# A change to a kernel

A Trainium2 kernel in raw Bass. Each change is traced through the code before it is run; then its result is given, and at the end why.

## The kernel

This version passes the check below.

~~~python
from contextlib import ExitStack
import concourse.bass as bass
from concourse import mybir
F32 = mybir.dt.float32
F32R = mybir.dt.float32r
BF16 = mybir.dt.bfloat16
I32 = mybir.dt.int32
ALU = mybir.AluOpType
ACT = mybir.ActivationFunctionType
BATCH, FIELDS, DIM, MAPS = 512, 39, 16, 128
DENSE, HID1, HID2 = 16, 512, 256
H1, H2 = HID1 // 128, HID2 // 128
TILE = 128
TILES = BATCH // TILE
SHIFTS = FIELDS // 2 + 1
PER_PASS = 3
ROWS = PER_PASS * FIELDS
PASSES = -(-SHIFTS // PER_PASS)
LAST_ROWS = (SHIFTS - PER_PASS * (PASSES - 1)) * FIELDS
UNITS = 4
UNIT_B = TILE // UNITS
UNIT = UNIT_B * DIM
PART_D = 8
CHUNK = 128 // DIM
UNIT_CHUNKS = UNIT_B // CHUNK
AUG = FIELDS + 1
SMALL_BLOCKS = 10
SMALL_COLS = SMALL_BLOCKS * DIM
PER_BANK = 512 // SMALL_COLS
PICK_BANKS = 6
PICKS = 27
PICKED = 4
ALL = tuple(range(PASSES))
SPLIT = ((1, 3, 4, 6), ALL, ALL, ALL)
ROUND_LAG, REMAINDER_LAG, LAG = 1, 2, 4
BUFFERS = LAG + 1
PREPARE_AT = (17, 16, 16)
ROTATED_UNITS = 4
SUM_GROUP = 3
FINISH_AT = (14, 14, 21)
TURNED = 3
def by_dma(t, u):
    return t * UNITS + u >= ROTATED_UNITS
def prepare_steps(t):
    first = [[("split", 0, i, 0)] for i in range(4)] if t == 0 else []
    return first + [[("split", t, i, 1)] for i in range(4)] + [[]] + [[("parts", t, g, 0) for g in range(DIM // PART_D)]] + [[("left", t, 0, 0)]] * by_dma(t, 0)
def chunk_steps(t, u):
    own = range(u * UNIT_CHUNKS, (u + 1) * UNIT_CHUNKS)
    stages = ("turn", "spread", "gram")
    return [[]] + [[(kind, t, c - n, 0) for n, kind in enumerate(stages) if c - n in own]
                   for c in range(own[0], own[-1] + len(stages))]
def finish_steps(t):
    return ([[("sum", t, m, 0)] for m in range(0, FIELDS, SUM_GROUP)]
            + [[("hidden", t, k, 0)] for k in range(H1 + H2)] + [[("y", t, 0, 0)]])
def schedule():
    steps = sum(prepare_steps(0), []) + [("fold", 0, 0, 0)]
    passes = [(t, u, k) for t in range(TILES) for u in range(UNITS) for k in range(PASSES)]
    prepare, chunks, finish = [], [], []
    at = 0
    while at < len(passes) + LAG or chunks or finish:
        t, i = divmod(at, UNITS * PASSES)
        if t + 1 < TILES and i == PREPARE_AT[t]:
            prepare = prepare_steps(t + 1)
        if 0 < t < TILES and i == FINISH_AT[t - 1]:
            finish = finish_steps(t - 1)
        if t < TILES and i == 0:
            steps += sum(prepare, [])
            prepare = []
        if at < len(passes):
            t, u, k = passes[at]
            if by_dma(t, u + 1) and u + 1 < UNITS and k == 0:
                steps.append(("left", t, u + 1, 0))
            if not by_dma(t, u):
                steps += [("left", t, u, 0)] * (k == 0) + [("rotate", t, u, k)]
            steps.append(("multiply", t, u, k))
        for work in (prepare, finish, chunks):
            if work:
                steps += work.pop(0)
        for kind, lag in (("round", ROUND_LAG), ("remainder", REMAINDER_LAG)):
            if lag <= at < len(passes) + lag:
                t, u, k = passes[at - lag]
                if k in SPLIT[t]:
                    steps.append((kind, t, u, k))
        if LAG <= at < len(passes) + LAG:
            t, u, k = passes[at - LAG]
            steps.append(("contract", t, u, k))
            if k == PASSES - 1:
                chunks += chunk_steps(t, u)
        at += 1
    return steps + sum(finish_steps(TILES - 1), [])
STEPS = schedule()
def picked_tables(n_small):
    return [n_small, min(n_small, PICKS - n_small)] + [0] * (TILES - 2)
class Fills:
    def __init__(self, banks):
        self.banks, self.number, self.of, self.before, self.last = banks, {}, {}, {}, {}
    def add(self, step, bank):
        self.before[step] = self.last.get(bank)
        self.last[bank] = self.number[step] = len(self.number)
        self.of[step] = self.banks[bank]
    def up_to(self, step):
        return self.number[step] + 1
def build(nc, ids, tables, small, pick_ids, lane_block, W0_pairs, W0_mirror, W1, dense_t, W_top1, b_top1, W_top2, b_top2, W_top3,
          rotations, eye, same_row, out):
    n_small = small.shape[1] // SMALL_COLS
    n_picked = picked_tables(n_small)
    picks = [(t, f) for t in range(2) for f in range(n_picked[t])]
    groups = [slice(a, min(a + PER_BANK, len(picks))) for a in range(0, len(picks), PER_BANK)]
    def runs(n):
        return sum(len({t for t, _ in picks[g]}) for g in groups[:n])
    ctx = ExitStack()
    with ctx:
        def sb(name, shape, dt=F32):
            return ctx.enter_context(nc.sbuf_tensor(name, shape, dt))
        def banks(name, n):
            return [ctx.enter_context(nc.psum_tensor(f"{name}{i}", [128, 512], F32)) for i in range(n)]
        def sem(name):
            return ctx.enter_context(nc.semaphore(name))
        ids_sb = sb("ids_sb", [TILE, TILES, FIELDS], I32)
        rot_f32 = sb("rot_f32", [ROWS, (1 + PASSES) * ROWS])
        rot = sb("rot", [ROWS, 1 + PASSES, ROWS], BF16)
        eye_sb = sb("eye_sb", [128, 128])
        eye_bf = sb("eye_bf", [128, 128], BF16)
        same_sb = sb("same_sb", [128, CHUNK])
        pair_w = sb("pair_w", [ROWS, PASSES, MAPS])
        mirror_w = sb("mirror_w", [ROWS, PASSES, MAPS])
        pair_hi = sb("pair_hi", [ROWS, PASSES, MAPS], F32R)
        pair_lo = sb("pair_lo", [ROWS, PASSES, MAPS], F32R)
        w1_sb = sb("w1_sb", [MAPS, FIELDS, MAPS])
        wt1 = sb("wt1", [128, 2, HID1])
        wt1_dense = sb("wt1_dense", [DENSE, HID1])
        wt2 = sb("wt2", [128, H1, HID2])
        wt3 = sb("wt3", [128, H2])
        bt1 = sb("bt1", [128, H1])
        bt2 = sb("bt2", [128, H2])
        dense_sb = sb("dense_sb", [DENSE, BATCH])
        emb = [sb(f"emb{i}", [TILE, FIELDS, DIM]) for i in range(2)]
        rest = sb("rest", [TILE, FIELDS, DIM])
        parts = sb("parts", [TILE, DIM, ROWS], BF16)
        parts_t = [sb(f"parts_t{i}", [ROWS, TILE, DIM], BF16) for i in range(2)]
        left = sb("left", [ROWS, TILE * DIM])
        right = [sb(f"right{i}", [ROWS, PASSES, UNIT]) for i in range(2)]
        prod = [sb(f"prod{i}", [ROWS, UNIT]) for i in range(BUFFERS)]
        prod_hi = [sb(f"prod_hi{i}", [ROWS, UNIT], F32R) for i in range(BUFFERS)]
        prod_lo = [sb(f"prod_lo{i}", [ROWS, UNIT], F32R) for i in range(BUFFERS)]
        x1 = sb("x1", [MAPS, TILE * DIM])
        turned = [sb(f"turned{i}", [128, MAPS + FIELDS]) for i in range(TURNED)]
        blocks = [sb(f"blocks{i}", [128, CHUNK, AUG]) for i in range(TURNED)]
        gram_flat = [sb(f"gram{i}", [MAPS, AUG * TILE]) for i in range(2)]
        gram = [g[:, :].rearrange("n (m b) -> n m b", b=TILE) for g in gram_flat]
        z2 = sb("z2", [MAPS, TILE])
        h1 = sb("h1", [128, H1, TILE])
        h2 = sb("h2", [128, H2, TILE])
        y_sb = sb("y_sb", [1, BATCH])
        lane_block_sb = sb("lane_block_sb", [128, 1 + SMALL_BLOCKS])
        block_id = sb("block_id", [TILE, len(picks)], I32)
        block_mask = sb("block_mask", [TILE, len(picks), SMALL_BLOCKS])
        pick_ids_sb = sb("pick_ids_sb", [len(picks), TILE], I32)
        lane_id = sb("lane_id", [len(picks), TILE], BF16)
        ids_cols, table_cols, pick_cols = len(picks) * TILE, n_small * SMALL_COLS, PER_BANK * SMALL_COLS
        one_hot = gram_flat[0][:, 0:ids_cols].rearrange("v (f b) -> v f b", b=TILE)
        small_sb = gram_flat[1][:, 0:table_cols].rearrange("v (f h d) -> v f h d", h=SMALL_BLOCKS, d=DIM)
        picked = [gram_flat[1][:, table_cols + i * pick_cols:table_cols + (i + 1) * pick_cols].rearrange(
            "b (f h d) -> b f h d", h=SMALL_BLOCKS, d=DIM) for i in range(PICKED)]
        factors = Fills(banks("factors", 2))
        turns = Fills(banks("turns", 2))
        sums = Fills(banks("sums", 2))
        grams = Fills(banks("grams", 1))
        tops = Fills(banks("tops", 1))
        splits, remainders, diagonals = {}, {}, {}
        unit_bank = 0
        for s in STEPS:
            kind, t, i, k = s
            if kind == "rotate":
                factors.add(s, len(factors.number) % 2)
            if kind == "split":
                splits[t, i, k] = len(splits) // 4 + 1
            if kind == "remainder":
                remainders[t, i, k] = len(remainders)
            if kind == "spread":
                diagonals[s] = len(diagonals)
            if kind in ("parts", "turn", "left"):
                turns.add(s, len(turns.number) % 2)
            if kind == "contract" and k == 0:
                unit_bank = 1 - unit_bank
            if kind == "contract" and k == PASSES - 1:
                sums.add(s, unit_bank)
            if kind == "hidden":
                over = t == TILES - 1
                sums.add(s, i % 2 if over else 1 - unit_bank)
            if kind == "gram":
                grams.add(s, 0)
            if (kind == "sum" and i == 0) or kind == "y":
                tops.add(s, 0)
        ids_in, consts_in, pairs_in = sem("ids_in"), sem("consts_in"), sem("pairs_in")
        w1_in, top_in, out_written = sem("w1_in"), sem("top_in"), sem("out_written")
        TOP_IN = 7 * 16
        pick_ids_in, eye_in = sem("pick_ids_in"), sem("eye_in")
        lane_ready = sem("lane_ready")
        lanes_full = sem("lanes_full")
        picks_out = sem("picks_out")
        small_in = [sem(f"small_in{g}") for g in range(-(-n_small // PER_BANK))]
        one_hot_ready = sem("one_hot_ready")
        picks_full = sem("picks_full")
        gathered = [sem(f"gathered{i}") for i in range(2)]
        small_picked = sem("small_picked")
        high_ready, rest_ready, mid_ready = sem("high_ready"), sem("rest_ready"), sem("mid_ready")
        own_step = sem("own_step")
        parts_ready = sem("parts_ready")
        consts_ready = sem("consts_ready")
        pair_w_ready = sem("pair_w_ready")
        factors_full = sem("factors_full")
        factors_in = [[sem(f"factors_in{i}_{k}") for k in range(PASSES)] for i in range(2)]
        products_ready = sem("products_ready")
        contracted = sem("contracted")
        turns_full, turns_out = sem("turns_full"), sem("turns_out")
        sums_full, sums_out = sem("sums_full"), sem("sums_out")
        grams_full, grams_out = sem("grams_full"), sem("grams_out")
        tops_full, tops_out = sem("tops_full"), sem("tops_out")
        hi_ready = sem("hi_ready")
        lo_ready = sem("lo_ready")
        blocks_ready = sem("blocks_ready")
        block = ctx.enter_context(nc.Block())
        def unit(step):
            return slice(step[2] * UNIT, (step[2] + 1) * UNIT)
        def number(t, u, k):
            return (t * UNITS + u) * PASSES + k
        def distances(k):
            return range(k * PER_PASS, min((k + 1) * PER_PASS, SHIFTS))
        def pass_rows(k):
            return slice(0, ROWS if k < PASSES - 1 else LAST_ROWS)
        def buffer(buffers, step):
            _, t, u, k = step
            return buffers[((t * UNITS + u) * PASSES + k) % BUFFERS]
        def split_fields(step):
            _, t, _, large = step
            return slice(0, FIELDS) if t else slice(n_small, FIELDS) if large else slice(0, n_small)
        def part(i, fs):
            return parts[:, :, i * FIELDS + fs.start:i * FIELDS + fs.stop].rearrange("b d m -> b m d")
        def chunk_buffer(buffers, step):
            return buffers[(step[1] * UNITS * UNIT_CHUNKS + step[2]) % TURNED]
        def pick_bank(g):
            return (factors.banks + turns.banks + sums.banks)[g % PICK_BANKS]
        def lane_bank(g):
            return (grams.banks + tops.banks)[g % 2]
        def batch_rows(t):
            return slice(t * TILE, (t + 1) * TILE)
        @block.sync
        def _(sp):
            sp.dma_start(ids_sb[:, :, :], ids.rearrange("(t p) f -> p t f", p=TILE)).then_inc(ids_in, 16)
            sp.dma_start(pick_ids_sb[:, :], pick_ids).then_inc(pick_ids_in, 16)
            sp.dma_start(eye_sb[:, :], eye).then_inc(eye_in, 16)
            sp.dma_start(lane_block_sb[:, :], lane_block).then_inc(pick_ids_in, 16)
            for g in range(len(small_in)):
                fs = slice(g * PER_BANK, min((g + 1) * PER_BANK, n_small))
                sp.dma_start(small_sb[:, fs, :, :].rearrange("v f h d -> v (f h d)"),
                              small[:, fs.start * SMALL_COLS:fs.stop * SMALL_COLS]).then_inc(small_in[g], 16)
            sp.dma_start(rot_f32[:, :], rotations).then_inc(consts_in, 16)
            sp.dma_start(same_sb[:, :], same_row).then_inc(consts_in, 16)
            full = (PASSES - 1) * ROWS
            for dst, src in ((pair_w, W0_pairs), (mirror_w, W0_mirror)):
                sp.dma_start(dst[:, 0:PASSES - 1, :],
                             src[0:full, :].rearrange("(t p) o -> p t o", p=ROWS)).then_inc(pairs_in, 16)
                sp.dma_start(dst[0:LAST_ROWS, PASSES - 1, :], src[full:full + LAST_ROWS, :]).then_inc(pairs_in, 16)
            sp.dma_start(w1_sb[:, :, :], W1.rearrange("(m n) o -> n m o", n=MAPS)).then_inc(w1_in, 16)
            sp.dma_start(wt1[:, :, :], W_top1[0:2 * MAPS, :].rearrange("(k p) h -> p k h", p=128)).then_inc(top_in, 16)
            sp.dma_start(wt1_dense[:, :], W_top1[2 * MAPS:2 * MAPS + DENSE, :]).then_inc(top_in, 16)
            sp.dma_start(wt2[:, :, :], W_top2.rearrange("(k p) h -> p k h", p=128)).then_inc(top_in, 16)
            sp.dma_start(wt3[:, :], W_top3).then_inc(top_in, 16)
            sp.dma_start(bt1[:, :], b_top1).then_inc(top_in, 16)
            sp.dma_start(bt2[:, :], b_top2).then_inc(top_in, 16)
            sp.dma_start(dense_sb[:, :], dense_t).then_inc(top_in, 16)
            for s in STEPS:
                kind, t, u, _ = s
                if kind == "left" and by_dma(t, u):
                    sp.wait_ge(turns_out, turns.up_to(s))
                    w = t * UNITS + u
                    for k in range(PASSES):
                        if w - 2 >= ROTATED_UNITS:
                            sp.wait_ge(products_ready, number(0, w - 2, k) + 1)
                        for j, d in enumerate(distances(k)):
                            sp.dma_start(right[w % 2][j * FIELDS:(j + 1) * FIELDS, k, :],
                                         left[d:d + FIELDS, unit(s)]).then_inc(factors_in[w % 2][k], 16)
            sp.wait_ge(tops_out, len(tops.number))
            sp.dma_start(out.rearrange("b one -> one b"), y_sb[:, :]).then_inc(out_written, 16)
            sp.wait_ge(out_written, 16)
        @block.gpsimd
        def _(pool):
            pool.wait_ge(ids_in, 16)
            for t in range(TILES):
                if t >= 2:
                    pool.wait_ge(rest_ready, splits[t - 2, 1, 1])
                for f in range(n_picked[t], FIELDS):
                    nc.gpsimd.indirect_dma_start(
                        emb[t % 2][:, f, :], None, tables[f],
                        bass.IndirectOffsetOnAxis(ap=ids_sb[:, t, f:f + 1], axis=0)).then_inc(gathered[t % 2], 16)
        @block.vector
        def _(dve):
            own = 0
            def then_wait(ins):
                nonlocal own
                own += 1
                ins.then_inc(own_step, 1)
                dve.wait_ge(own_step, own)
            dve.wait_ge(pick_ids_in, 32)
            then_wait(nc.vector.tensor_scalar(pick_ids_sb[:, :], pick_ids_sb[:, :], 127, None, ALU.bitwise_and))
            nc.vector.tensor_copy(lane_id[:, :], pick_ids_sb[:, :]).then_inc(lane_ready, 1)
            dve.wait_ge(eye_in, 16)
            nc.vector.tensor_copy(eye_bf[:, :], eye_sb[:, :]).then_inc(lane_ready, 1)
            dve.wait_ge(ids_in, 16)
            for t in range(2):
                then_wait(nc.vector.tensor_scalar(block_id[:, t * n_small:t * n_small + n_picked[t]],
                                                  ids_sb[:, t, 0:n_picked[t]], 7, None, ALU.logical_shift_right))
            then_wait(nc.vector.tensor_tensor(
                block_mask[:, :, :], block_id[:, :].unsqueeze(2).to_broadcast([TILE, len(picks), SMALL_BLOCKS]),
                lane_block_sb[:, 1:].unsqueeze(1).to_broadcast([TILE, len(picks), SMALL_BLOCKS]), ALU.is_equal))
            def compare_lanes(i):
                g = groups[i]
                dve.wait_ge(lanes_full, i + 1)
                nc.vector.tensor_scalar(one_hot[:, g, :].rearrange("v f b -> v (f b)"),
                                        lane_bank(i)[:, 0:(g.stop - g.start) * TILE], lane_block_sb[:, 0:1], None,
                                        ALU.is_equal).then_inc(one_hot_ready, 1)
            def mask_blocks(i):
                g = groups[i]
                n = g.stop - g.start
                dve.wait_ge(picks_full, i + 1)
                if i >= PICKED:
                    dve.wait_ge(small_picked, runs(i - PICKED + 1))
                nc.vector.tensor_tensor(
                    picked[i % PICKED][:, 0:n, :, :],
                    pick_bank(i)[:, 0:n * SMALL_COLS].rearrange("b (f h d) -> b f h d", f=n, h=SMALL_BLOCKS),
                    block_mask[:, g, :].unsqueeze(3).to_broadcast([TILE, n, SMALL_BLOCKS, DIM]), ALU.mult).then_inc(picks_out, 1)
            def add_blocks(i):
                g = groups[i]
                dve.wait_ge(picks_out, i + 1)
                for t in range(2):
                    own_picks = [p for p in range(g.start, g.stop) if picks[p][0] == t]
                    if own_picks:
                        at, n, f = own_picks[0] - g.start, len(own_picks), picks[own_picks[0]][1]
                        nc.vector.tensor_reduce(
                            emb[t][:, f:f + n, :], picked[i % PICKED][:, at:at + n, :, :].rearrange("b f h d -> b f d h"),
                            mybir.AxisListType.X, ALU.add).then_inc(small_picked, 1)
            for i in range(len(groups) + 3):
                for stage, lag in ((compare_lanes, 0), (mask_blocks, 2), (add_blocks, 3)):
                    if 0 <= i - lag < len(groups):
                        stage(i - lag)
            dve.wait_ge(consts_in, 32)
            nc.vector.tensor_copy(rot[:, :, :], rot_f32[:, :].rearrange("p (k q) -> p k q", q=ROWS)).then_inc(consts_ready, 1)
            for buf in blocks:
                nc.vector.tensor_copy(buf[:, :, FIELDS:AUG].rearrange("p c one -> p (c one)"), same_sb[:, :]).then_inc(consts_ready, 1)
            def fold_weights():
                dve.wait_ge(pairs_in, 64)
                for rows, ks in ((slice(0, ROWS), slice(0, PASSES - 1)), (slice(0, LAST_ROWS), slice(PASSES - 1, PASSES))):
                    then_wait(nc.vector.tensor_tensor(pair_w[rows, ks, :], pair_w[rows, ks, :], mirror_w[rows, ks, :], ALU.add))
                    if ks.start == 0:
                        then_wait(nc.vector.tensor_scalar(pair_w[0:FIELDS, 0, :], pair_w[0:FIELDS, 0, :], 0.5, None, ALU.mult))
                    then_wait(nc.vector.tensor_copy(pair_hi[rows, ks, :], pair_w[rows, ks, :]))
                    then_wait(nc.vector.tensor_tensor(pair_lo[rows, ks, :], pair_w[rows, ks, :],
                                                      pair_hi[rows, ks, :].bitcast(F32), ALU.subtract))
                dve.sem_inc(pair_w_ready, 1)
            def split_embeddings(s):
                _, t, i, _ = s
                fs = split_fields(s)
                if i == 1:
                    dve.wait_ge(high_ready, splits[s[1:]])
                    nc.vector.tensor_tensor(rest[:, fs, :], emb[t % 2][:, fs, :], part(0, fs), ALU.subtract).then_inc(rest_ready, 1)
                if i == 3:
                    dve.wait_ge(mid_ready, splits[s[1:]])
                    nc.vector.tensor_tensor(part(2, fs), rest[:, fs, :], part(1, fs), ALU.subtract).then_inc(parts_ready, 1)
            def multiply_pairs(s):
                _, t, u, k = s
                rows = pass_rows(k)
                if k == 0:
                    dve.wait_ge(turns_out, turns.up_to(("left", t, u, 0)))
                if by_dma(t, u):
                    w = t * UNITS + u
                    uses = len(range(w, ROTATED_UNITS - 1, -2))
                    dve.wait_ge(factors_in[w % 2][k], 16 * len(distances(k)) * uses)
                    factor = right[w % 2][rows, k, :]
                    last = number(t, u, k) - BUFFERS
                    t0, u0, k0 = last // (UNITS * PASSES), last // PASSES % UNITS, last % PASSES
                    if k0 == PASSES - 1:
                        dve.wait_ge(sums_full, sums.up_to(("contract", t0, u0, k0)))
                    else:
                        dve.wait_ge(contracted, last - last // PASSES + 1)
                else:
                    factor = factors.of["rotate", t, u, k][rows, :]
                    dve.wait_ge(factors_full, factors.up_to(("rotate", t, u, k)))
                nc.vector.tensor_tensor(buffer(prod, s)[rows, :], left[rows, unit(s)], factor,
                                        ALU.mult).then_inc(products_ready, 1)
            def take_remainder(s):
                rows = pass_rows(s[3])
                dve.wait_ge(hi_ready, remainders[s[1:]] + 1)
                nc.vector.tensor_tensor(buffer(prod_lo, s)[rows, :], buffer(prod, s)[rows, :],
                                        buffer(prod_hi, s)[rows, :].bitcast(F32), ALU.subtract).then_inc(lo_ready, 1)
            def spread_fields(s):
                _, t, c, _ = s
                dve.wait_ge(turns_out, turns.up_to(("turn", t, c, 0)))
                fields = chunk_buffer(turned, s)[:, MAPS:MAPS + FIELDS]
                nc.vector.tensor_tensor(chunk_buffer(blocks, s)[:, :, 0:FIELDS],
                                        fields.unsqueeze(1).to_broadcast([128, CHUNK, FIELDS]),
                                        same_sb[:, :].unsqueeze(2).to_broadcast([128, CHUNK, FIELDS]),
                                        ALU.mult).then_inc(blocks_ready, 1)
            for s in STEPS:
                kind, t, i, k = s
                if kind == "split":
                    split_embeddings(s)
                if kind == "fold":
                    fold_weights()
                if kind == "multiply":
                    multiply_pairs(s)
                if kind == "remainder":
                    take_remainder(s)
                if kind == "spread":
                    spread_fields(s)
        @block.scalar
        def _(act):
            for s in STEPS:
                kind, t, i, k = s
                if kind == "split" and i == 0:
                    fs = split_fields(s)
                    if k:
                        fetched = sum(FIELDS - n_picked[u] for u in range(t % 2, t + 1, 2))
                        act.wait_ge(gathered[t % 2], 16 * fetched)
                    else:
                        act.wait_ge(small_picked, runs(len(groups)))
                    nc.scalar.copy(part(0, fs), emb[t % 2][:, fs, :]).then_inc(high_ready, 1)
                if kind == "split" and i == 2:
                    fs = split_fields(s)
                    act.wait_ge(rest_ready, splits[s[1:]])
                    nc.scalar.copy(part(1, fs), rest[:, fs, :]).then_inc(mid_ready, 1)
                if kind == "parts":
                    act.wait_ge(turns_full, turns.up_to(s))
                    nc.scalar.copy(parts_t[t % 2][:, :, i * PART_D:(i + 1) * PART_D].rearrange("q b d -> q d b"),
                                   turns.of[s][0:ROWS, 0:PART_D * TILE // 2].bitcast(BF16).rearrange(
                                       "q (d b) -> q d b", b=TILE)).then_inc(turns_out, 1)
                if kind == "left":
                    act.wait_ge(turns_full, turns.up_to(s))
                    if t:
                        act.wait_ge(products_ready, number(t - 1, i, PASSES - 1) + 1)
                    nc.scalar.copy(left[:, unit(s)], turns.of[s][0:ROWS, :]).then_inc(turns_out, 1)
                if kind == "round":
                    act.wait_ge(products_ready, number(t, i, k) + 1)
                    nc.scalar.copy(buffer(prod_hi, s)[pass_rows(k), :], buffer(prod, s)[pass_rows(k), :]).then_inc(hi_ready, 1)
                if kind == "contract" and k == PASSES - 1:
                    act.wait_ge(sums_full, sums.up_to(s))
                    nc.scalar.copy(x1[:, unit(s)], sums.of[s][:, :]).then_inc(sums_out, 1)
                if kind == "turn":
                    act.wait_ge(turns_full, turns.up_to(s))
                    nc.scalar.copy(chunk_buffer(turned, s)[:, :], turns.of[s][:, 0:MAPS + FIELDS]).then_inc(turns_out, 1)
                if kind == "gram":
                    act.wait_ge(grams_full, grams.up_to(s))
                    nc.scalar.copy(gram[t % 2][:, :, i * CHUNK:(i + 1) * CHUNK],
                                   grams.of[s][:, 0:CHUNK * AUG].rearrange("n (b m) -> n m b", m=AUG)).then_inc(grams_out, 1)
                if kind == "sum" and i + SUM_GROUP >= FIELDS:
                    first = (kind, t, 0, 0)
                    act.wait_ge(tops_full, tops.up_to(first))
                    nc.scalar.copy(z2[:, :], tops.of[first][:, 0:TILE]).then_inc(tops_out, 1)
                if kind == "hidden":
                    h, bias, n = (h1, bt1, i) if i < H1 else (h2, bt2, i - H1)
                    act.wait_ge(top_in, TOP_IN)
                    act.wait_ge(sums_full, sums.up_to(s))
                    nc.scalar.activation(h[:, n, :], sums.of[s][:, 0:TILE], ACT.Relu, bias=bias[:, n:n + 1]).then_inc(sums_out, 1)
                if kind == "y":
                    act.wait_ge(tops_full, tops.up_to(s))
                    nc.scalar.copy(y_sb[:, batch_rows(t)], tops.of[s][0:1, 0:TILE]).then_inc(tops_out, 1)
        @block.tensor
        def _(pe):
            mm = nc.tensor.matmul
            def wait_free(fills, out_sem, s):
                if fills.before[s] is not None:
                    pe.wait_ge(out_sem, fills.before[s] + 1)
            def transpose_parts(s):
                _, t, g, _ = s
                pe.wait_ge(parts_ready, splits[t, 3, 1])
                wait_free(turns, turns_out, s)
                dst = turns.of[s][0:ROWS, 0:PART_D * TILE // 2].bitcast(BF16)
                for i in range(PART_D):
                    last = nc.tensor.transpose(dst[:, i * TILE:(i + 1) * TILE], parts[:, g * PART_D + i, :], eye_bf[:, :])
                last.then_inc(turns_full, 1)
            def columns(t, u):
                return parts_t[t % 2][:, u * UNIT_B:(u + 1) * UNIT_B, :].rearrange("q b d -> q (b d)")
            def left_factor(s):
                _, t, u, _ = s
                pe.wait_ge(turns_out, turns.up_to(("parts", t, DIM // PART_D - 1, 0)))
                wait_free(turns, turns_out, s)
                mm(turns.of[s][0:ROWS, :], rot[:, 0, :], columns(t, u), start=True, stop=True).then_inc(turns_full, 1)
            def rotate(s):
                _, t, u, k = s
                wait_free(factors, products_ready, s)
                mm(factors.of[s][0:ROWS, :], rot[:, 1 + k, :], columns(t, u), start=True, stop=True).then_inc(factors_full, 1)
            def contract(s):
                _, t, u, k = s
                rows, fill = pass_rows(k), ("contract", t, u, PASSES - 1)
                if k == 0:
                    pe.wait_ge(pair_w_ready, 1)
                    wait_free(sums, sums_out, fill)
                if k in SPLIT[t]:
                    pe.wait_ge(lo_ready, remainders[s[1:]] + 1)
                    hi, lo = buffer(prod_hi, s)[rows, :], buffer(prod_lo, s)[rows, :]
                    terms = [(pair_hi[rows, k, :], hi), (pair_lo[rows, k, :], hi), (pair_hi[rows, k, :], lo)]
                else:
                    pe.wait_ge(products_ready, number(t, u, k) + 1)
                    terms = [(pair_w[rows, k, :], buffer(prod, s)[rows, :])]
                for n, (weights, moving) in enumerate(terms):
                    last = mm(sums.of[fill][:, :], weights, moving, start=(k == 0 and n == 0),
                              stop=(k == PASSES - 1 and n == len(terms) - 1))
                last.then_inc(sums_full if k == PASSES - 1 else contracted, 1)
            def turn_over(s):
                _, t, c, _ = s
                cols = slice(c * CHUNK * DIM, (c + 1) * CHUNK * DIM)
                wait_free(turns, turns_out, s)
                chunk = parts_t[t % 2][:, c * CHUNK:(c + 1) * CHUNK, :].rearrange("q b d -> q (b d)")
                mm(turns.of[s][:, MAPS:MAPS + FIELDS], chunk, rot[:, 0, 0:FIELDS], start=True, stop=True)
                if c % UNIT_CHUNKS == 0:
                    pe.wait_ge(sums_out, sums.up_to(("contract", t, c // UNIT_CHUNKS, PASSES - 1)))
                nc.tensor.transpose(turns.of[s][:, 0:MAPS], x1[:, cols], eye_sb[:, :]).then_inc(turns_full, 1)
            def gram_block(s):
                _, t, c, _ = s
                wait_free(grams, grams_out, s)
                pe.wait_ge(blocks_ready, diagonals["spread", t, c, 0] + 1)
                mm(grams.of[s][:, 0:CHUNK * AUG], chunk_buffer(turned, s)[:, 0:MAPS],
                   chunk_buffer(blocks, s)[:, :, :].rearrange("p b m -> p (b m)"), start=True, stop=True).then_inc(grams_full, 1)
            def layer2(s):
                _, t, m0, _ = s
                acc = tops.of["sum", t, 0, 0][:, 0:TILE]
                if m0 == 0:
                    wait_free(tops, tops_out, s)
                    pe.wait_ge(w1_in, 16)
                    pe.wait_ge(grams_out, grams.up_to(("gram", t, UNITS * UNIT_CHUNKS - 1, 0)))
                for m in range(m0, min(m0 + SUM_GROUP, FIELDS)):
                    last = mm(acc, w1_sb[:, m, :], gram[t % 2][:, m, :], start=(m == 0), stop=(m == FIELDS - 1))
                if m == FIELDS - 1:
                    last.then_inc(tops_full, 1)
            def hidden(s):
                _, t, i, _ = s
                wait_free(sums, sums_out, s)
                acc = sums.of[s][:, 0:TILE]
                if i < H1:
                    cols = slice(i * 128, (i + 1) * 128)
                    pe.wait_ge(top_in, TOP_IN)
                    mm(acc, wt1[:, 0, cols], gram[t % 2][:, FIELDS, :], start=True, stop=False)
                    mm(acc, wt1_dense[:, cols], dense_sb[:, batch_rows(t)], start=False, stop=False)
                    pe.wait_ge(tops_out, tops.up_to(("sum", t, 0, 0)))
                    mm(acc, wt1[:, 1, cols], z2[:, :], start=False, stop=True).then_inc(sums_full, 1)
                else:
                    pe.wait_ge(sums_out, sums.up_to(("hidden", t, H1 - 1, 0)))
                    for j in range(H1):
                        last = mm(acc, wt2[:, j, (i - H1) * 128:(i - H1 + 1) * 128], h1[:, j, :], start=(j == 0), stop=(j == H1 - 1))
                    last.then_inc(sums_full, 1)
            def output(s):
                t = s[1]
                wait_free(tops, tops_out, s)
                pe.wait_ge(sums_out, sums.up_to(("hidden", t, H1 + H2 - 1, 0)))
                for j in range(H2):
                    last = mm(tops.of[s][0:1, 0:TILE], wt3[:, j:j + 1], h2[:, j, :], start=(j == 0), stop=(j == H2 - 1))
                last.then_inc(tops_full, 1)
            pe.wait_ge(lane_ready, 2)
            for i in range(len(groups) + 1):
                if i < len(groups):
                    g = groups[i]
                    if i >= 2:
                        pe.wait_ge(one_hot_ready, i - 1)
                    for p in range(g.start, g.stop):
                        n = p - g.start
                        last = mm(lane_bank(i)[:, n * TILE:(n + 1) * TILE],
                                  eye_bf[0:len(picks), p:p + 1].to_broadcast([len(picks), 128]), lane_id[:, :],
                                  start=True, stop=True)
                    last.then_inc(lanes_full, 1)
                if i > 0:
                    i -= 1
                    g = groups[i]
                    if i < len(small_in):
                        pe.wait_ge(small_in[i], 16)
                    if i >= PICK_BANKS:
                        pe.wait_ge(picks_out, i - PICK_BANKS + 1)
                    pe.wait_ge(one_hot_ready, i + 1)
                    for p in range(g.start, g.stop):
                        n = p - g.start
                        last = mm(pick_bank(i)[:, n * SMALL_COLS:(n + 1) * SMALL_COLS], one_hot[:, p, :],
                                  small_sb[:, picks[p][1], :, :].rearrange("v h d -> v (h d)"), start=True, stop=True)
                    last.then_inc(picks_full, 1)
            pe.wait_ge(consts_ready, 3)
            do = {"parts": transpose_parts, "left": left_factor, "rotate": rotate, "contract": contract, "turn": turn_over,
                  "gram": gram_block, "sum": layer2, "hidden": hidden, "y": output}
            for s in STEPS:
                if s[0] in do:
                    do[s[0]](s)
def kernel(**inputs):
    import numpy as np
    import concourse.bacc as bacc
    from concourse.bass_utils import run_bass_kernel_spmd
    field = np.arange(ROWS) % FIELDS
    distance = np.arange(ROWS) // FIELDS
    shifts = [0 * distance] + [PER_PASS * k + distance for k in range(PASSES)]
    rotations = np.concatenate([(field[:, None] == (field + s)[None, :] % FIELDS) for s in shifts], axis=1)
    eye = np.eye(128, dtype=np.float32)
    same_row = (np.arange(128)[:, None] // DIM == np.arange(CHUNK)[None, :])
    sizes = [inputs[f"tbl_{f}"].shape[0] for f in range(FIELDS)]
    order = [f for f in range(FIELDS) if sizes[f] <= 128 * SMALL_BLOCKS]
    n_small = len(order)
    order += [f for f in range(FIELDS) if sizes[f] > 128 * SMALL_BLOCKS]
    small = np.zeros((n_small, SMALL_BLOCKS * 128, DIM), np.float32)
    for i, f in enumerate(order[:n_small]):
        small[i, :sizes[f]] = np.asarray(inputs[f"tbl_{f}"])
    small = small.reshape(n_small, SMALL_BLOCKS, 128, DIM).transpose(2, 0, 1, 3).reshape(128, -1)
    ids = np.ascontiguousarray(np.asarray(inputs["ids"])[:, order])
    pick_ids = np.concatenate([ids[t * TILE:(t + 1) * TILE, :n].T for t, n in enumerate(picked_tables(n_small))])
    lane_block = np.concatenate([np.arange(128)[:, None], np.tile(np.arange(SMALL_BLOCKS), (128, 1))], axis=1)
    W0 = np.asarray(inputs["L0_rec_W0"]).reshape(FIELDS, FIELDS, MAPS)[order][:, order]
    m = np.tile(np.arange(FIELDS), SHIFTS)
    n = (m + np.repeat(np.arange(SHIFTS), FIELDS)) % FIELDS
    arrays = {
        "ids": ids,
        "small": np.ascontiguousarray(small),
        "pick_ids": pick_ids,
        "lane_block": lane_block.astype(np.float32),
        **{f"tbl_{f}": np.asarray(inputs[f"tbl_{f}"]) for f in range(FIELDS)},
        "W0_pairs": np.ascontiguousarray(W0[m, n]),
        "W0_mirror": np.ascontiguousarray(W0[n, m]),
        "W1": np.asarray(inputs["L0_rec_W1"]).reshape(FIELDS, MAPS, MAPS)[order].reshape(-1, MAPS),
        "dense_t": np.ascontiguousarray(np.asarray(inputs["dense_ctx"]).T),
        "W_top1": np.asarray(inputs["W_top1"]),
        "W_top2": np.asarray(inputs["W_top2"]),
        **{name: np.ascontiguousarray(np.asarray(inputs[name]).reshape(-1, 128).T)
           for name in ("b_top1", "b_top2", "W_top3")},
        "rotations": rotations.astype(np.float32),
        "eye": eye,
        "same_row": same_row.astype(np.float32),
    }
    nc = bacc.Bacc("TRN2", target_bir_lowering=False, num_devices=1)
    ap = {name: nc.dram_tensor(name, a.shape, mybir.dt.from_np(a.dtype), kind="ExternalInput").ap()
          for name, a in arrays.items()}
    out = nc.dram_tensor("out", (BATCH, 1), F32, kind="ExternalOutput").ap()
    build(nc, ap["ids"], [ap[f"tbl_{f}"] for f in order], ap["small"], ap["pick_ids"], ap["lane_block"], ap["W0_pairs"], ap["W0_mirror"], ap["W1"],
          ap["dense_t"], ap["W_top1"], ap["b_top1"], ap["W_top2"], ap["b_top2"], ap["W_top3"],
          ap["rotations"], ap["eye"], ap["same_row"], out)
    result = run_bass_kernel_spmd(nc, [arrays], core_ids=[0])
    return result.results[0]["out"]
~~~

## The check

Each version is built for the chip and then run in the instruction-level simulator with its race detector on. The run must end, and the outputs must be finite and agree with the reference within bounds. A version can fail by a data race, a semaphore race, a deadlock, NaN or inf, wrong values, a read of memory that it has not written, or a refusal by the build. The simulator fills memory that was never written with NaN and refuses most reads of bytes that still belong to an earlier tile.

## Change 1, to the kernel above

~~~diff
--- before.py
+++ after.py
@@ -35,15 +35,16 @@
 ROUND_LAG, REMAINDER_LAG, LAG = 1, 2, 4
 BUFFERS = LAG + 1
 PREPARE_AT = (17, 16, 16)
-ROTATED_UNITS = 4
+HALF = 2
+RIGHTS = 10
 SUM_GROUP = 3
 FINISH_AT = (14, 14, 21)
 TURNED = 3
-def by_dma(t, u):
-    return t * UNITS + u >= ROTATED_UNITS
+def by_dma(t):
+    return t > 0
 def prepare_steps(t):
     first = [[("split", 0, i, 0)] for i in range(4)] if t == 0 else []
-    return first + [[("split", t, i, 1)] for i in range(4)] + [[]] + [[("parts", t, g, 0) for g in range(DIM // PART_D)]] + [[("left", t, 0, 0)]] * by_dma(t, 0)
+    return first + [[("split", t, i, 1)] for i in range(4)] + [[]] + [[("parts", t, g, 0) for g in range(DIM // PART_D)]] + [[("left", t, u, 0) for u in range(HALF)]] * by_dma(t)
 def chunk_steps(t, u):
     own = range(u * UNIT_CHUNKS, (u + 1) * UNIT_CHUNKS)
     stages = ("turn", "spread", "gram")
@@ -68,9 +69,9 @@
             prepare = []
         if at < len(passes):
             t, u, k = passes[at]
-            if by_dma(t, u + 1) and u + 1 < UNITS and k == 0:
-                steps.append(("left", t, u + 1, 0))
-            if not by_dma(t, u):
+            if by_dma(t) and u % HALF == HALF - 1 and u + 1 < UNITS and k == 0:
+                steps += [("left", t, u + 1 + n, 0) for n in range(HALF)]
+            if not by_dma(t):
                 steps += [("left", t, u, 0)] * (k == 0) + [("rotate", t, u, k)]
             steps.append(("multiply", t, u, k))
         for work in (prepare, finish, chunks):
@@ -117,13 +118,11 @@
         def sem(name):
             return ctx.enter_context(nc.semaphore(name))
         ids_sb = sb("ids_sb", [TILE, TILES, FIELDS], I32)
-        rot_f32 = sb("rot_f32", [ROWS, (1 + PASSES) * ROWS])
         rot = sb("rot", [ROWS, 1 + PASSES, ROWS], BF16)
         eye_sb = sb("eye_sb", [128, 128])
         eye_bf = sb("eye_bf", [128, 128], BF16)
         same_sb = sb("same_sb", [128, CHUNK])
         pair_w = sb("pair_w", [ROWS, PASSES, MAPS])
-        mirror_w = sb("mirror_w", [ROWS, PASSES, MAPS])
         pair_hi = sb("pair_hi", [ROWS, PASSES, MAPS], F32R)
         pair_lo = sb("pair_lo", [ROWS, PASSES, MAPS], F32R)
         w1_sb = sb("w1_sb", [MAPS, FIELDS, MAPS])
@@ -139,7 +138,9 @@
         parts = sb("parts", [TILE, DIM, ROWS], BF16)
         parts_t = [sb(f"parts_t{i}", [ROWS, TILE, DIM], BF16) for i in range(2)]
         left = sb("left", [ROWS, TILE * DIM])
-        right = [sb(f"right{i}", [ROWS, PASSES, UNIT]) for i in range(2)]
+        right = [sb(f"right{i}", [ROWS, HALF * UNIT]) for i in range(RIGHTS)]
+        rot_f32 = right[0][:, 0:(1 + PASSES) * ROWS]
+        mirror_w = right[1][:, 0:PASSES * MAPS].rearrange("p (k o) -> p k o", o=MAPS)
         prod = [sb(f"prod{i}", [ROWS, UNIT]) for i in range(BUFFERS)]
         prod_hi = [sb(f"prod_hi{i}", [ROWS, UNIT], F32R) for i in range(BUFFERS)]
         prod_lo = [sb(f"prod_lo{i}", [ROWS, UNIT], F32R) for i in range(BUFFERS)]
@@ -210,7 +211,7 @@
         consts_ready = sem("consts_ready")
         pair_w_ready = sem("pair_w_ready")
         factors_full = sem("factors_full")
-        factors_in = [[sem(f"factors_in{i}_{k}") for k in range(PASSES)] for i in range(2)]
+        factors_in = [sem(f"factors_in{i}") for i in range(RIGHTS)]
         products_ready = sem("products_ready")
         contracted = sem("contracted")
         turns_full, turns_out = sem("turns_full"), sem("turns_out")
@@ -227,6 +228,10 @@
             return (t * UNITS + u) * PASSES + k
         def distances(k):
             return range(k * PER_PASS, min((k + 1) * PER_PASS, SHIFTS))
+        def right_number(t, u, k):
+            return ((t - 1) * UNITS // HALF + u // HALF) * PASSES + k
+        def right_dmas(n):
+            return sum(len(distances(i % PASSES)) for i in range(n % RIGHTS, n + 1, RIGHTS))
         def pass_rows(k):
             return slice(0, ROWS if k < PASSES - 1 else LAST_ROWS)
         def buffer(buffers, step):
@@ -255,7 +260,7 @@
                 fs = slice(g * PER_BANK, min((g + 1) * PER_BANK, n_small))
                 sp.dma_start(small_sb[:, fs, :, :].rearrange("v f h d -> v (f h d)"),
                               small[:, fs.start * SMALL_COLS:fs.stop * SMALL_COLS]).then_inc(small_in[g], 16)
-            sp.dma_start(rot_f32[:, :], rotations).then_inc(consts_in, 16)
+            sp.dma_start(rot_f32, rotations).then_inc(consts_in, 16)
             sp.dma_start(same_sb[:, :], same_row).then_inc(consts_in, 16)
             full = (PASSES - 1) * ROWS
             for dst, src in ((pair_w, W0_pairs), (mirror_w, W0_mirror)):
@@ -272,15 +277,17 @@
             sp.dma_start(dense_sb[:, :], dense_t).then_inc(top_in, 16)
             for s in STEPS:
                 kind, t, u, _ = s
-                if kind == "left" and by_dma(t, u):
+                if kind == "left" and by_dma(t) and u % HALF == HALF - 1:
                     sp.wait_ge(turns_out, turns.up_to(s))
-                    w = t * UNITS + u
+                    cols = slice((u + 1 - HALF) * UNIT, (u + 1) * UNIT)
                     for k in range(PASSES):
-                        if w - 2 >= ROTATED_UNITS:
-                            sp.wait_ge(products_ready, number(0, w - 2, k) + 1)
+                        n = right_number(t, u, k)
+                        if n >= RIGHTS:
+                            h, k0 = divmod(n - RIGHTS, PASSES)
+                            sp.wait_ge(products_ready, number(1, h * HALF + HALF - 1, k0) + 1)
                         for j, d in enumerate(distances(k)):
-                            sp.dma_start(right[w % 2][j * FIELDS:(j + 1) * FIELDS, k, :],
-                                         left[d:d + FIELDS, unit(s)]).then_inc(factors_in[w % 2][k], 16)
+                            sp.dma_start(right[n % RIGHTS][j * FIELDS:(j + 1) * FIELDS, :],
+                                         left[d:d + FIELDS, cols]).then_inc(factors_in[n % RIGHTS], 16)
             sp.wait_ge(tops_out, len(tops.number))
             sp.dma_start(out.rearrange("b one -> one b"), y_sb[:, :]).then_inc(out_written, 16)
             sp.wait_ge(out_written, 16)
@@ -345,7 +352,7 @@
                     if 0 <= i - lag < len(groups):
                         stage(i - lag)
             dve.wait_ge(consts_in, 32)
-            nc.vector.tensor_copy(rot[:, :, :], rot_f32[:, :].rearrange("p (k q) -> p k q", q=ROWS)).then_inc(consts_ready, 1)
+            nc.vector.tensor_copy(rot[:, :, :], rot_f32.rearrange("p (k q) -> p k q", q=ROWS)).then_inc(consts_ready, 1)
             for buf in blocks:
                 nc.vector.tensor_copy(buf[:, :, FIELDS:AUG].rearrange("p c one -> p (c one)"), same_sb[:, :]).then_inc(consts_ready, 1)
             def fold_weights():
@@ -372,11 +379,10 @@
                 rows = pass_rows(k)
                 if k == 0:
                     dve.wait_ge(turns_out, turns.up_to(("left", t, u, 0)))
-                if by_dma(t, u):
-                    w = t * UNITS + u
-                    uses = len(range(w, ROTATED_UNITS - 1, -2))
-                    dve.wait_ge(factors_in[w % 2][k], 16 * len(distances(k)) * uses)
-                    factor = right[w % 2][rows, k, :]
+                if by_dma(t):
+                    n = right_number(t, u, k)
+                    dve.wait_ge(factors_in[n % RIGHTS], 16 * right_dmas(n))
+                    factor = right[n % RIGHTS][rows, u % HALF * UNIT:(u % HALF + 1) * UNIT]
                     last = number(t, u, k) - BUFFERS
                     t0, u0, k0 = last // (UNITS * PASSES), last // PASSES % UNITS, last % PASSES
                     if k0 == PASSES - 1:
~~~

### Trace

1. The diff, hunk by hunk.
 - Constants: `ROTATED_UNITS` goes; `HALF = 2` and `RIGHTS = 10` arrive; `by_dma` takes `t` only.
 - `prepare_steps`: one step now holds `left` for units 0 and 1.
 - `schedule`: at u=1, k=0 the lefts of units 2 and 3 are emitted.
 - Buffers: `rot_f32` and `mirror_w` lose their own tensors and become views of `right[0]` and `right[1]`; `right` becomes ten `[ROWS, 1024]` tensors.
 - Semaphores: `factors_in` becomes ten, one per buffer.
 - Helpers: `right_number` and `right_dmas`.
 - Sync: the constants load writes the view; the loop issues DMAs of two units' columns per pass.
 - DVE: the `rot` copy reads the view; `multiply_pairs` waits and reads by `n % RIGHTS`.

2. Constants: SHIFTS=20, PASSES=7, ROWS=117, LAST_ROWS=78, UNIT=512. The old `by_dma` was true from global unit 4, which is t≥1, so `t > 0` selects the same units. Every call printed now passes one argument. The `rotate` steps stay for t=0 only.

3. Does the SBUF total still fit? Growth is 40960−28672−3744−3584 = 4960 bytes per partition, so it is summed. Small inputs: ids 624, rot 1872, eyes 768, same 32, which is 3296. Pair weights 3×3584 give 14048. w1 19968, wt1 4096, wt1_dense 2048, wt2 4096, wt3 and biases 32, dense 2048 give 46336. emb 4992, rest 2496, parts 3744, parts_t 8192, left 8192 give 73952. right 40960 gives 114912. The three prod rings, 30720, give 145632. x1 8192, turned 2004, blocks 3840 give 159668. gram 40960 gives 200628. z2 512, h1 2048, h2 1024, y 2048 give 206260. The lane and pick tensors, with at most 27 picks, add 44+108+1080+512+256, giving 208260. The Trainium skill puts usable SBUF at about 208 KiB, 212992 bytes. The margin is 4732 bytes, and rounding some sixty tensors to 32 bytes cannot use it up.

4. View shapes: `right[0][:, 0:(1 + PASSES) * ROWS]` takes 936 of 1024 columns; `right[1][:, 0:PASSES * MAPS]` takes 896. Both have 117 partitions. `mirror_w[0:LAST_ROWS, PASSES - 1, :]` slices a rearranged view, the same kind of view as `small_sb`. DMA and DVE operands keep their partition in dim 0.

5. Can DMA n=0 land in `right[0]` before the `rot` copy has read it? Sync first waits `turns_out` for `left(1,1)`. The ScalarE copy behind that count waited `products_ready` ≥ number(0,1,6)+1 = 14. Those multiplies come after the `rot` copy on DVE, and their factors come from PE after `pe.wait_ge(consts_ready, 3)`, where the `rot` copy is the first of the increments and PE reads `rot`. The chain holds.

6. Can n=1 land in `right[1]` before `fold_weights` has finished with `mirror_w`? The fold reads it in adds wrapped by `then_wait`, so DVE itself waits for their completion before going on. Step `fold` stands before every `multiply`, and product 14 precedes the copy that frees sync. The initial loads into both views are finished too: DVE waited `consts_in` 32 and `pairs_in` 64. The views are dead by then.

7. Numbering. (1,0,k) and (1,1,k) give n=k; (1,2..3,k) give 7+k; (2,0..1,k) give 14+k; the last is (3,3,6), n=41. `right_dmas(0)`=3, so the wait is 48. n=10 (k=3) reuses slot 0: 3+3=6, wait 96. n=16 reuses slot 6: n=6 gave 2, n=16 (k=2) gives 3, total 5, wait 80. n=41 uses slot 1: n=1,11,21,31,41 have k=1,4,0,3,6, 3+3+3+3+2=14, wait 224. Sync issues exactly `distances(k)` DMAs for each n on that slot's semaphore.

8. Could increments of two generations fill one wait? n=10 is issued after `number(1, 1, 0)`+1 products: divmod(0,7)=(0,0), h·2+1=1. That is the last reader of n=0, unit 1. That multiply had itself waited for all 48. For n=24, divmod(14,7)=(2,0), number(1,5,0)=(4+5)·7=63, which is (2,1,0), the last reader of n=14. For n=41, 31 gives (4,3), number(1,9,3), which is (3,1,3), matching n=31. Waiting for the full sum of several DMAs is sound, as the Trainium skill says only the full increment means that data has landed. No later generation can contribute.

9. Which bytes does the multiply read? `right[n % RIGHTS][rows, u % HALF * UNIT:...]`: u=0 takes columns 0..511, u=1 takes 512..1023. The DMA source is `left[d:d + FIELDS, cols]`, cols (u−1)·512..(u+1)·512 for odd u, the same order. Pass 6 has distances 18 and 19, which fill rows 0..77; `pass_rows(6)` reads 78. Source rows end at 19+39=58 ≤ 117. No unwritten byte is read.

10. Is `left` overwritten while a wide DMA still reads it? ScalarE's `left(t,i)` waits number(t−1,i,6)+1. By then DVE has run multiplies (t−1,i,0..6), each after a full wait on its half's DMA n. All seven passes' DMAs that touch unit i belong to that half, so both columns are released together. For t=1 the previous tile used no DMA.

11. Is `left` complete before sync reads it? Sync waits `turns.up_to` of the odd unit's `left`; the even one has the lower number, and ScalarE increments in STEPS order. DVE waits at k==0 for its own `left`.

12. Deadlock over the earlier lefts? At t=0, i=23, ScalarE's `left(1,1)` needs product 14 while 23 products are already ahead of it in the order. At t=1, i=7, `left(1,3)` needs product 28, emitted earlier. Sync then holds at n=10 for multiply (1,1,0), which needs only n=0. n=14 and n=20 need (1,1,4) and (1,3,3), whose DMAs n=4 and n=10 precede on the queue. At t=2 the pair `left(2,2)`, `left(2,3)` needs tile 1's products only. Every wait points backward.

13. PSUM banks: `turns.add` follows the new STEPS order, alternating two banks; PE fills and ScalarE drains in that order, with `wait_free` on the previous fill of the bank. Two consecutive lefts take different banks, and a `turn` next waits for the older one. `parts_t[t % 2]` is refilled only at tile t+2's `parts` step, after the lefts at i=7 and the turns of tile t on PE.

14. `prod` reuse: `last = number − 5` and its two waits are untouched, and the units taking that branch are unchanged, so the ring stays guarded.

15. Weighing: no fault was found. The riskiest new access is the first DMA into `right[0]` and `right[1]` over the startup constants; it is closed by `act.wait_ge(products_ready, number(t - 1, i, PASSES - 1) + 1)` ahead of the `turns_out` that sync awaits. Space, with about 4.6 KiB spare, is the residual doubt. The forecast is a pass.

Verdict before the run: it passes the check (chance of passing: 92 in 100).

### Result

The version passed the check.

## Why change 1 passed

A near version was refused by the build:

~~~text
AssertionError: ran out of SBUF while allocating tensor y_sb (dt.float32[1, 512]); need 2048B, have 1184B (base=228160, top=229344)
  line 641, in kernel: build(nc, ap["ids"], [ap[f"tbl_{f}"] for f in order], ap["small"], ap["pick_ids"], ap["lane_block"], ap["W0_pairs"], ap["W0_mirror"], ap["W1"],
  line 155, in build: y_sb = sb("y_sb", [1, BATCH])
  line 115, in sb: return ctx.enter_context(nc.sbuf_tensor(name, shape, dt))
~~~

From that version to this one:

~~~diff
--- before.py
+++ after.py
@@ -119,5 +119,4 @@
             return ctx.enter_context(nc.semaphore(name))
         ids_sb = sb("ids_sb", [TILE, TILES, FIELDS], I32)
-        rot_f32 = sb("rot_f32", [ROWS, (1 + PASSES) * ROWS])
         rot = sb("rot", [ROWS, 1 + PASSES, ROWS], BF16)
         eye_sb = sb("eye_sb", [128, 128])
@@ -125,5 +124,4 @@
         same_sb = sb("same_sb", [128, CHUNK])
         pair_w = sb("pair_w", [ROWS, PASSES, MAPS])
-        mirror_w = sb("mirror_w", [ROWS, PASSES, MAPS])
         pair_hi = sb("pair_hi", [ROWS, PASSES, MAPS], F32R)
         pair_lo = sb("pair_lo", [ROWS, PASSES, MAPS], F32R)
@@ -142,4 +140,6 @@
         left = sb("left", [ROWS, TILE * DIM])
         right = [sb(f"right{i}", [ROWS, HALF * UNIT]) for i in range(RIGHTS)]
+        rot_f32 = right[0][:, 0:(1 + PASSES) * ROWS]
+        mirror_w = right[1][:, 0:PASSES * MAPS].rearrange("p (k o) -> p k o", o=MAPS)
         prod = [sb(f"prod{i}", [ROWS, UNIT]) for i in range(BUFFERS)]
         prod_hi = [sb(f"prod_hi{i}", [ROWS, UNIT], F32R) for i in range(BUFFERS)]
@@ -261,5 +261,5 @@
                 sp.dma_start(small_sb[:, fs, :, :].rearrange("v f h d -> v (f h d)"),
                               small[:, fs.start * SMALL_COLS:fs.stop * SMALL_COLS]).then_inc(small_in[g], 16)
-            sp.dma_start(rot_f32[:, :], rotations).then_inc(consts_in, 16)
+            sp.dma_start(rot_f32, rotations).then_inc(consts_in, 16)
             sp.dma_start(same_sb[:, :], same_row).then_inc(consts_in, 16)
             full = (PASSES - 1) * ROWS
@@ -353,5 +353,5 @@
                         stage(i - lag)
             dve.wait_ge(consts_in, 32)
-            nc.vector.tensor_copy(rot[:, :, :], rot_f32[:, :].rearrange("p (k q) -> p k q", q=ROWS)).then_inc(consts_ready, 1)
+            nc.vector.tensor_copy(rot[:, :, :], rot_f32.rearrange("p (k q) -> p k q", q=ROWS)).then_inc(consts_ready, 1)
             for buf in blocks:
                 nc.vector.tensor_copy(buf[:, :, FIELDS:AUG].rearrange("p c one -> p (c one)"), same_sb[:, :]).then_inc(consts_ready, 1)
~~~

The decisive rule, from the message, is that a partition's allocations must end by `top=229344`. The near version kept `rot_f32` (936 columns, 3744 bytes) and `mirror_w` (896 columns, 3584 bytes) as tensors of their own. At `y_sb` its base was 228160, which left 1184 bytes for 2048. The differing lines remove those 7328 bytes by making both names views of `right[0]` and `right[1]`, so 8512 bytes remain there. After `y_sb` and the lane and pick tensors (about 2048 bytes for 27 picks) roughly 4.3 KiB (4416 bytes) is spare.

The views bring the one new hazard: a factor DMA could overwrite constants still in use. From the code, sync first waits `turns_out` for `left(1,1)`. ScalarE makes that copy only after `act.wait_ge(products_ready, number(t - 1, i, PASSES - 1) + 1)`, a wait for 14. Product 14 follows, on DVE, the `rot` copy and the fold. Each fold operation passes through `then_wait`, and the rotated products need PE, which waited `consts_ready` for 3, so the `rot` copy has completed. No run removed this wait; what its absence would do is not run.

On a chip. No chip run of this version is shown, and a pass in the simulator leaves that open.

The trace in hindsight. The forecast was right. Step 3 decided the space question and steps 5 and 6 the reuse of the two buffers; the near version's message bears out the space sum. Step 12 is false in one count: "23 products are already ahead of it". `left(1,1)` is emitted at i=23 after that trip's `multiply`, so 24 are ahead; the conclusion stands. Its closing "Every wait points backward" is also false in the order of STEPS: at the step `left(1,3)` sync waits for multiply (1,1,0), which is emitted after that step. There is still no deadlock, because the DMAs that this multiply and the ones before it on DVE need are those of n=0 to 6, which sync has already issued, and its other waits, on `left(1,1)` and on the contraction (1,0,2), are for work emitted before it. Step 3's 4732 bytes is the unrounded margin under 212992; at the message's top about 4416 remain, so its doubt about space is settled. Its bound of 27 picks comes from `PICKS` in `picked_tables`; the number of small tables rests on table sizes that are not printed. The other counts recompute as written.

To carry over. When startup constants become views of buffers that are refilled later, add up the bytes the views save against the allocation limit, and trace the first refill back through its waits to the last read of the constants.
